# Two-layer graph attention by edge counts, with residual and layer norm

A Trainium2 kernel in Tile, and a series of changes to it. Each change is traced through the code, then its result is given.

`build_counts` turns every edge into a key `dst * N + src`, counts equal keys in rounds of 625 edges on VectorE, and adds the counts into the DRAM `table` with indirect DMAs issued from GpSimd; each round's five scatters wait on the five of the round before, and the first round waits on the fills that zero `table`. `project` builds `kT` and `v` for two heads. `attend` walks 25 row tiles times two heads: `front` loads the count rows `m`, masks absent edges with `gone`, forms scores, row maxima and the count-weighted exponentials `s`, and `back` transposes `s` and multiplies it by `v` in PSUM, one unit behind `front`. Layer 1 runs this twice for four heads and writes `hT`; layer 2 runs it once, accumulates into `y` with the residual, and normalises each row. Tile's tracked dependencies order the on-chip tiles, and manual `DEP` edges order the accesses to `table`.

## The reference

~~~python
import numpy as np
import jax
import jax.numpy as jnp
def _softmax(x, axis=-1):
    return jax.nn.softmax(x, axis=axis)
def _gelu(x):
    return jax.nn.gelu(x, approximate=True)
def _silu(x):
    return jax.nn.silu(x)
def _sigmoid(x):
    return jax.nn.sigmoid(x)
def _layernorm(x, axis=-1, eps=1e-05):
    m = jnp.mean(x, axis=axis, keepdims=True)
    v = jnp.var(x, axis=axis, keepdims=True)
    return (x - m) / jnp.sqrt(v + eps)
def _scatter_add(tgt, idx, src, axis=0):
    return tgt.at[idx].add(src)
def _segment_sum(src, seg, n):
    return jax.ops.segment_sum(src, seg, n)
kernel_name = 'mk_gnn_resnorm_d1_gnn_r16_6e1e0a'
def setup_inputs(seed: int=0):
    np.random.seed(seed)
    _w = jnp.asarray
    def _rec_inputs():
        import jax
        import jax.numpy as jnp
        _gk = jax.random.key(seed)
        x = -0.0008691 + 1 * jax.random.normal(jax.random.fold_in(_gk, 1), (3125, 128), jnp.float32)
        _s = jax.random.randint(jax.random.fold_in(_gk, 2), (50000,), 0, 3125, jnp.int32)
        _d = jax.random.randint(jax.random.fold_in(_gk, 3), (50000,), 0, 3125, jnp.int32)
        _loop = jnp.arange(3125, dtype=jnp.int32)
        src = jnp.concatenate([_s, _d, _loop])
        dst = jnp.concatenate([_d, _s, _loop])
        _o = jnp.argsort(dst, stable=True)
        src = src[_o]
        dst = dst[_o]
        return (x, src, dst)
    x, src, dst = _rec_inputs()
    def _L0_gnn_setup():
        import jax, jax.numpy as jnp
        import numpy as np
        N = 625
        E = 10000
        IN = 128
        H1, C1 = (4, 128)
        H2, C2 = (2, 128)
        def transformer_conv(x, src, dst, Wq, bq, Wk, bk, Wv, bv, Ws, bs, H, C, concat):
            n = x.shape[0]
            q = (x @ Wq + bq).reshape(n, H, C)
            k = (x @ Wk + bk).reshape(n, H, C)
            v = (x @ Wv + bv).reshape(n, H, C)
            alpha = jnp.einsum('ehc,ehc->eh', q[dst], k[src]) / jnp.sqrt(jnp.float32(C))
            amax = jax.ops.segment_max(alpha, dst, num_segments=n)
            amax = jax.lax.stop_gradient(jnp.where(jnp.isfinite(amax), amax, 0.0))
            p = jnp.exp(alpha - amax[dst])
            denom = jax.ops.segment_sum(p, dst, num_segments=n) + 1e-16
            out = jax.ops.segment_sum(p[:, :, None] * v[src], dst, num_segments=n)
            out = out / denom[:, :, None]
            out = out.reshape(n, H * C) if concat else out.mean(axis=1)
            return out + x @ Ws + bs
        key = jax.random.key(seed)
        ks = jax.random.split(key, 20)
        w = lambda k, s: jax.random.normal(k, s, jnp.float32) * 0.02
        inp = {'x': jax.random.normal(ks[0], (N, IN), jnp.float32), 'edge_index': jax.random.randint(ks[1], (2, E), 0, N, jnp.int32), 'Wq1': w(ks[2], (IN, H1 * C1)), 'bq1': w(ks[3], (H1 * C1,)), 'Wk1': w(ks[4], (IN, H1 * C1)), 'bk1': w(ks[5], (H1 * C1,)), 'Wv1': w(ks[6], (IN, H1 * C1)), 'bv1': w(ks[7], (H1 * C1,)), 'Ws1': w(ks[8], (IN, H1 * C1)), 'bs1': w(ks[9], (H1 * C1,)), 'Wq2': w(ks[10], (H1 * C1, H2 * C2)), 'bq2': w(ks[11], (H2 * C2,)), 'Wk2': w(ks[12], (H1 * C1, H2 * C2)), 'bk2': w(ks[13], (H2 * C2,)), 'Wv2': w(ks[14], (H1 * C1, H2 * C2)), 'bv2': w(ks[15], (H2 * C2,)), 'Ws2': w(ks[16], (H1 * C1, C2)), 'bs2': w(ks[17], (C2,))}
        return inp
    _L0_gnn_all = _L0_gnn_setup()
    _L0_gnn_in = {k: v for k, v in _L0_gnn_all.items() if k in ('Wq1', 'bq1', 'Wk1', 'bk1', 'Wv1', 'bv1', 'Ws1', 'bs1', 'Wq2', 'bq2', 'Wk2', 'bk2', 'Wv2', 'bv2', 'Ws2', 'bs2')}
    del _L0_gnn_all
    return {'x': x, 'src': src, 'dst': dst, 'L0_gnn_Wq1': _L0_gnn_in['Wq1'], 'L0_gnn_bq1': _L0_gnn_in['bq1'], 'L0_gnn_Wk1': _L0_gnn_in['Wk1'], 'L0_gnn_bk1': _L0_gnn_in['bk1'], 'L0_gnn_Wv1': _L0_gnn_in['Wv1'], 'L0_gnn_bv1': _L0_gnn_in['bv1'], 'L0_gnn_Ws1': _L0_gnn_in['Ws1'], 'L0_gnn_bs1': _L0_gnn_in['bs1'], 'L0_gnn_Wq2': _L0_gnn_in['Wq2'], 'L0_gnn_bq2': _L0_gnn_in['bq2'], 'L0_gnn_Wk2': _L0_gnn_in['Wk2'], 'L0_gnn_bk2': _L0_gnn_in['bk2'], 'L0_gnn_Wv2': _L0_gnn_in['Wv2'], 'L0_gnn_bv2': _L0_gnn_in['bv2'], 'L0_gnn_Ws2': _L0_gnn_in['Ws2'], 'L0_gnn_bs2': _L0_gnn_in['bs2']}
def reference(x, src, dst, L0_gnn_Wq1, L0_gnn_bq1, L0_gnn_Wk1, L0_gnn_bk1, L0_gnn_Wv1, L0_gnn_bv1, L0_gnn_Ws1, L0_gnn_bs1, L0_gnn_Wq2, L0_gnn_bq2, L0_gnn_Wk2, L0_gnn_bk2, L0_gnn_Wv2, L0_gnn_bv2, L0_gnn_Ws2, L0_gnn_bs2):
    import jax
    import jax.numpy as jnp
    def _L0_gnn_ref(x, edge_index, Wq1, bq1, Wk1, bk1, Wv1, bv1, Ws1, bs1, Wq2, bq2, Wk2, bk2, Wv2, bv2, Ws2, bs2):
        import jax, jax.numpy as jnp
        import numpy as np
        N = 625
        E = 10000
        IN = 128
        H1, C1 = (4, 128)
        H2, C2 = (2, 128)
        def transformer_conv(x, src, dst, Wq, bq, Wk, bk, Wv, bv, Ws, bs, H, C, concat):
            n = x.shape[0]
            q = (x @ Wq + bq).reshape(n, H, C)
            k = (x @ Wk + bk).reshape(n, H, C)
            v = (x @ Wv + bv).reshape(n, H, C)
            alpha = jnp.einsum('ehc,ehc->eh', q[dst], k[src]) / jnp.sqrt(jnp.float32(C))
            amax = jax.ops.segment_max(alpha, dst, num_segments=n)
            amax = jax.lax.stop_gradient(jnp.where(jnp.isfinite(amax), amax, 0.0))
            p = jnp.exp(alpha - amax[dst])
            denom = jax.ops.segment_sum(p, dst, num_segments=n) + 1e-16
            out = jax.ops.segment_sum(p[:, :, None] * v[src], dst, num_segments=n)
            out = out / denom[:, :, None]
            out = out.reshape(n, H * C) if concat else out.mean(axis=1)
            return out + x @ Ws + bs
        src, dst = (edge_index[0], edge_index[1])
        h = transformer_conv(x, src, dst, Wq1, bq1, Wk1, bk1, Wv1, bv1, Ws1, bs1, H1, C1, True)
        h = jax.nn.relu(h)
        out = transformer_conv(h, src, dst, Wq2, bq2, Wk2, bk2, Wv2, bv2, Ws2, bs2, H2, C2, False)
        return out
    edge_index = jnp.stack([src, dst])
    x = _layernorm(x + _L0_gnn_ref(x, edge_index, L0_gnn_Wq1, L0_gnn_bq1, L0_gnn_Wk1, L0_gnn_bk1, L0_gnn_Wv1, L0_gnn_bv1, L0_gnn_Ws1, L0_gnn_bs1, L0_gnn_Wq2, L0_gnn_bq2, L0_gnn_Wk2, L0_gnn_bk2, L0_gnn_Wv2, L0_gnn_bv2, L0_gnn_Ws2, L0_gnn_bs2), axis=-1)
    return x
_drawn_inputs = setup_inputs
def setup_inputs(seed=0):
    import zlib
    import numpy as np
    out = dict(_drawn_inputs(seed))
    spreads = {}
    factors = {'L0_gnn_Wq1': 8.0,
     'L0_gnn_bq1': 8.0,
     'L0_gnn_Wk1': 8.0,
     'L0_gnn_bk1': 64.0,
     'L0_gnn_Wv1': 4.489,
     'L0_gnn_bv1': 7.583,
     'L0_gnn_bs1': 8.0,
     'L0_gnn_Wq2': 8.0,
     'L0_gnn_bq2': 40.597,
     'L0_gnn_Wk2': 8.0,
     'L0_gnn_bk2': 64.0,
     'L0_gnn_bv2': 4.539,
     'L0_gnn_bs2': 2.871}
    for name, (base, spread) in spreads.items():
        noise = np.random.default_rng([zlib.crc32(name.encode()), seed]).standard_normal(out[name].shape)
        drawn = base * np.exp(spread * noise) if base else spread * noise
        out[name] = jnp.asarray(drawn.astype(out[name].dtype))
    for name, factor in factors.items():
        out[name] = (out[name] * factor).astype(out[name].dtype)
    return out
~~~

## The kernel

This version passes the check below.

~~~python
import math
from contextlib import ExitStack
import concourse.bass as bass
import concourse.tile as tile
from concourse import mybir
from concourse.masks import make_identity
from concourse._compat import with_exitstack
F32 = mybir.dt.float32
BF16 = mybir.dt.bfloat16
I32 = mybir.dt.int32
AF = mybir.ActivationFunctionType
ALU = mybir.AluOpType
AX = mybir.AxisListType
DEP = mybir.DependencyInfo(mybir.DependencyClass.Sync, mybir.DependencyReason.DATA)
N = 3125
P = 125
NT = N // P
C = 128
E = 103125
NCOL = E // P
RC = 5
GB = 5
NR = NCOL // RC
RE = RC * P
TABLE = 128 * 76300
ABSENT = -1e30
SCALE = 1.0 / math.sqrt(C)
CHUNKS = [(i * 500, min(500, N - i * 500)) for i in range(7)]
def build_counts(nc, tc, src, dst, table, keyd, ident, psum):
    with ExitStack() as ctx:
        once = ctx.enter_context(tc.tile_pool(name="m_once", bufs=1))
        work = ctx.enter_context(tc.tile_pool(name="m_work", bufs=2))
        zero = once.tile([128, TABLE // 128 // 50], F32, name="zero")
        nc.vector.memset(zero, 0.0)
        size = 128 * zero.shape[1]
        earlier = [
            nc.sync.dma_start(table[i * size:(i + 1) * size, :].rearrange("(p f) o -> p (f o)", p=128), zero)
            for i in range(50)
        ]
        blocks = [(0, 6, P), (6, 7, NCOL - 6 * P)]
        ends = once.tile([P, 2, 7, P], I32, name="ends")
        endf = once.tile([P, 2, 7, P], F32, name="endf")
        keyr = once.tile([P, 7, P], F32, name="keyr")
        for b0, b1, r in blocks:
            e0, e1 = b0 * P * P, min(b1 * P * P, E)
            for i, a in enumerate((dst, src)):
                nc.scalar.dma_start(ends[:r, i, b0:b1, :], a[e0:e1].rearrange("(b r p) -> r b p", r=r, p=P))
            nc.vector.tensor_copy(endf[:r, :, b0:b1, :], ends[:r, :, b0:b1, :])
            nc.vector.scalar_tensor_tensor(keyr[:r, b0:b1, :], endf[:r, 0, b0:b1, :], float(N),
                                           endf[:r, 1, b0:b1, :], op0=ALU.mult, op1=ALU.add)
            nc.scalar.dma_start(keyd[e0:e1].rearrange("(b r p) -> r b p", r=r, p=P), keyr[:r, b0:b1, :])
        keyc = once.tile([P, NCOL], F32, name="keyc")
        for b0, b1, r in blocks:
            for b in range(b0, b1):
                pt = psum.tile([P, 4, P], F32, name="pt")
                nc.tensor.transpose(pt[:, 0, :r], keyr[:r, b, :], ident[:r, :r])
                nc.vector.tensor_copy(keyc[:, b * P:b * P + r], pt[:, 0, :r])
        wide = (2 * RC - 1) * P
        weigh = once.tile([P, wide], F32, name="weigh")
        nc.gpsimd.iota(weigh, pattern=[[1, wide]], base=-(RC - 1) * P, channel_multiplier=-1,
                       allow_small_or_imprecise_dtypes=True)
        nc.vector.tensor_scalar(weigh, weigh, 0.0, 1023.0, op0=ALU.is_lt, op1=ALU.mult)
        nc.vector.tensor_scalar(weigh, weigh, 1.0, None, op0=ALU.add)
        spare = once.tile([P, GB, RC], F32, name="spare")
        nc.gpsimd.iota(spare, pattern=[[0, GB], [P, RC]], base=N * N, channel_multiplier=1,
                       allow_small_or_imprecise_dtypes=True)
        spare = spare.rearrange("p g c -> p (g c)")
        for g in range(0, NR, GB):
            keys = work.tile([128, GB * RE], F32, name="keys")
            nc.sync.dma_start(keys, keyd[g * RE:(g + GB) * RE].partition_broadcast(128))
            found = work.tile([P, GB * RC], F32, name="found")
            for k in range(GB * RC):
                rr, j = divmod(k, RC)
                c = g * RC + k
                same = work.tile([P, RE], F32, name="same")
                nc.vector.scalar_tensor_tensor(
                    same, keys[:P, rr * RE:(rr + 1) * RE], keyc[:, c:c + 1],
                    weigh[:, (RC - 1 - j) * P:(RC - 1 - j) * P + RE],
                    op0=ALU.is_equal, op1=ALU.mult, accum_out=found[:, k:k + 1])
            count = work.tile([P, GB * RC], F32, name="count")
            nc.vector.scalar_tensor_tensor(count, found, 1000.0, found, op0=ALU.is_lt, op1=ALU.mult)
            at = work.tile([P, GB * RC], F32, name="at")
            nc.vector.tensor_sub(at, keyc[:, g * RC:(g + GB) * RC], spare)
            nc.vector.scalar_tensor_tensor(at, found, 1000.0, at, op0=ALU.is_lt, op1=ALU.mult)
            index = work.tile([P, GB * RC], I32, name="index")
            nc.vector.tensor_add(index, at, spare)
            for rr in range(GB):
                now = []
                for j in range(RC):
                    k = rr * RC + j
                    s = nc.gpsimd.indirect_dma_start(
                        out=table, out_offset=bass.IndirectOffsetOnAxis(ap=index[:, k:k + 1], axis=0),
                        in_=count[:, k:k + 1], in_offset=None, compute_op=ALU.add)
                    for o in now:
                        tc.declare_no_dep(s.ins, o.ins, reason="other places of the table")
                    for o in earlier:
                        tc.add_manual_dep(s.ins, o.ins.name, DEP, reason="adds to what that left")
                    now.append(s)
                earlier = now
        return earlier
@with_exitstack
def kernel_body(
    ctx: ExitStack,
    tc: tile.TileContext,
    x: bass.AP, src: bass.AP, dst: bass.AP,
    wq1: bass.AP, bq1: bass.AP, wk1: bass.AP, bk1: bass.AP,
    wv1: bass.AP, bv1: bass.AP, ws1: bass.AP, bs1: bass.AP,
    wq2: bass.AP, bq2: bass.AP, wk2: bass.AP, bk2: bass.AP,
    wv2: bass.AP, bv2: bass.AP, ws2: bass.AP, bs2: bass.AP,
    out: bass.AP,
):
    nc = tc.nc
    dram = ctx.enter_context(tc.tile_pool(name="dram", bufs=1, space=bass.MemoryType.DRAM))
    once = ctx.enter_context(tc.tile_pool(name="once", bufs=1))
    table = dram.tile([TABLE, 1], F32, name="table")
    keyd = dram.tile([E], F32, name="keyd")
    ident = once.tile([128, 128], F32, name="ident")
    make_identity(nc, ident)
    eps = once.tile([P, 1], F32, name="eps")
    nc.vector.memset(eps, 1e-5)
    hT = once.tile([C, 4, N], F32, name="hT")
    kT = once.tile([C, 2, N], F32, name="kT")
    v = once.tile([P, NT, 2, C], F32, name="v")
    bias = once.tile([C, 12], F32, name="bias")
    small = ctx.enter_context(tc.tile_pool(name="small", bufs=3))
    ps_s = ctx.enter_context(tc.tile_pool(name="ps_s", bufs=3, space=bass.MemoryType.PSUM))
    ps_t = ctx.enter_context(tc.tile_pool(name="ps_t", bufs=2, space=bass.MemoryType.PSUM))
    ps_o = ctx.enter_context(tc.tile_pool(name="ps_o", bufs=1, space=bass.MemoryType.PSUM))
    ps_m = ctx.enter_context(tc.tile_pool(name="ps_m", bufs=2, space=bass.MemoryType.PSUM))
    rows = small.tile([12, C], F32, name="rows", bufs=1)
    n = 0
    for b in (bq1, bk1, bq2, bk2):
        h = b.shape[0] // C
        nc.scalar.dma_start(rows[n:n + h, :], b.rearrange("(h c) -> h c", c=C))
        n += h
    pb = ps_m.tile([C, 512], F32, name="pm")
    nc.tensor.transpose(pb[:, :12], rows, ident[:12, :12])
    nc.vector.tensor_copy(bias, pb[:, :12])
    def project(inT, wk, bk, wv, bv, h0):
        nk = len(inT)
        for h in range(2):
            for c0, w in CHUNKS:
                p = ps_s.tile([C, 512], F32, name="ps")
                for i in range(nk):
                    nc.tensor.matmul(p[:, :w], wk[:, i, (h0 + h) * C:(h0 + h + 1) * C], inT[i][:, c0:c0 + w],
                                     start=(i == 0), stop=(i == nk - 1))
                nc.scalar.activation(kT[:, h, c0:c0 + w], p[:, :w], AF.Identity, bias=bk[:, h0 + h:h0 + h + 1])
        for t in range(NT):
            p = ps_s.tile([C, 512], F32, name="ps")
            for i in range(nk):
                nc.tensor.matmul(p[:P, :2 * C], inT[i][:, t * P:(t + 1) * P], wv[:, i, h0 * C:(h0 + 2) * C],
                                 start=(i == 0), stop=(i == nk - 1))
            nc.vector.tensor_add(v[:, t].rearrange("p h c -> p (h c)"), p[:P, :2 * C], bv[:, h0 * C:(h0 + 2) * C])
    def attend(big, inT, wq, bq, h0, finish):
        nk = len(inT)
        state = {}
        def front(t, h):
            if h == 0:
                m = big.tile([P, N], F32, name="m")
                for r0, r1 in ((0, 112), (112, P)):
                    ld = nc.sync.dma_start(
                        m[r0:r1, :],
                        table[(t * P + r0) * N:(t * P + r1) * N, :].rearrange("(p f) o -> p (f o)", p=r1 - r0))
                    for o in counted:
                        tc.add_manual_dep(ld.ins, o.ins.name, DEP, reason="reads the counts")
                gone = big.tile([P, N], BF16, name="gone")
                nc.gpsimd.tensor_scalar(gone, m, 0.0, ABSENT, op0=ALU.is_equal, op1=ALU.mult)
                state["m"], state["gone"] = m, gone
            m, gone = state["m"], state["gone"]
            pq = ps_m.tile([C, 512], F32, name="pm")
            for i in range(nk):
                nc.tensor.matmul(pq[:, :P], wq[:, i, (h0 + h) * C:(h0 + h + 1) * C], inT[i][:, t * P:(t + 1) * P],
                                 start=(i == 0), stop=(i == nk - 1))
            qT = small.tile([C, P], F32, name="qT")
            nc.scalar.activation(qT, pq[:, :P], AF.Identity, bias=bq[:, h0 + h:h0 + h + 1])
            s = big.tile([P, N], F32, name="s")
            tops = small.tile([P, len(CHUNKS)], F32, name="tops")
            for i, (c0, w) in enumerate(CHUNKS):
                p = ps_s.tile([C, 512], F32, name="ps")
                nc.tensor.matmul(p[:P, :w], qT, kT[:, h, c0:c0 + w], start=True, stop=True)
                nc.vector.tensor_tensor_reduce(s[:, c0:c0 + w], p[:P, :w], gone[:, c0:c0 + w], SCALE, -3e38,
                                               op0=ALU.add, op1=ALU.max, accum_out=tops[:, i:i + 1])
            low = small.tile([P, 1], F32, name="low")
            nc.vector.tensor_reduce(low, tops, AX.X, ALU.max, negate=True)
            nc.vector.scalar_tensor_tensor(low, low, 1e28, low, op0=ALU.is_lt, op1=ALU.mult)
            nc.scalar.activation(s, s, AF.Exp, bias=low)
            den = small.tile([P, 1], F32, name="den")
            nc.vector.scalar_tensor_tensor(s, s, 1.0, m, op0=ALU.mult, op1=ALU.mult, accum_out=den)
            nc.vector.tensor_scalar(den, den, 1e-16, None, op0=ALU.add)
            nc.vector.reciprocal(den, den)
            return s, den
        def back(t, h, s, den):
            po = ps_o.tile([P, C], F32, name="po")
            for j0 in range(0, NT, 4):
                js = range(j0, min(j0 + 4, NT))
                pt = ps_t.tile([P, 4, P], F32, name="pt")
                for j in js:
                    nc.tensor.transpose(pt[:, j - j0, :], s[:, j * P:(j + 1) * P], ident[:P, :P])
                st = small.tile([P, 4, P], F32, name="st")
                nc.scalar.copy(st[:, :len(js), :], pt[:, :len(js), :])
                for j in js:
                    nc.tensor.matmul(po, st[:, j - j0, :], v[:, j, h, :], start=(j == 0), stop=(j == NT - 1))
            finish(t, h, po, den)
        units = [(t, h) for t in range(NT) for h in range(2)]
        ready = front(*units[0])
        for i, u in enumerate(units):
            following = front(*units[i + 1]) if i + 1 < len(units) else None
            back(*u, *ready)
            ready = following
    with ExitStack() as layer:
        lp = layer.enter_context(tc.tile_pool(name="layer1", bufs=1))
        w1 = []
        for name, w in (("wq1", wq1), ("wk1", wk1), ("wv1", wv1), ("ws1", ws1)):
            w1.append(lp.tile([C, 1, 4 * C], F32, name=name))
            nc.scalar.dma_start(w1[-1][:, 0, :], w)
        wq, wk, wv, ws = w1
        bv = lp.tile([P, 4 * C], F32, name="bv1")
        nc.scalar.dma_start(bv, bv1.partition_broadcast(P))
        bs = lp.tile([P, 4 * C], F32, name="bs1")
        nc.scalar.dma_start(bs, bs1.partition_broadcast(P))
        xT = lp.tile([C, N], F32, name="xT")
        for t in range(NT):
            xr = small.tile([P, C], F32, name="xr")
            nc.scalar.dma_start(xr, x[t * P:(t + 1) * P, :])
            px = ps_m.tile([C, 512], F32, name="pm")
            nc.tensor.transpose(px[:, :P], xr, ident[:P, :P])
            nc.vector.tensor_copy(xT[:, t * P:(t + 1) * P], px[:, :P])
        for h0 in (0, 2):
            def finish1(t, h, o, den, h0=h0):
                hs = slice((h0 + h) * C, (h0 + h + 1) * C)
                pk = ps_m.tile([C, 512], F32, name="pm")
                nc.tensor.matmul(pk[:P, :C], xT[:, t * P:(t + 1) * P], ws[:, 0, hs], start=True, stop=True)
                hr = small.tile([P, C], F32, name="hr")
                nc.vector.tensor_add(hr, pk[:P, :C], bs[:, hs])
                nc.vector.scalar_tensor_tensor(hr, o, den, hr, op0=ALU.mult, op1=ALU.add)
                ph = ps_m.tile([C, 512], F32, name="pm")
                nc.tensor.transpose(ph[:, :P], hr, ident[:P, :P])
                nc.scalar.activation(hT[:, h0 + h, t * P:(t + 1) * P], ph[:, :P], AF.Relu)
            project([xT], wk, bias[:, 4:8], wv, bv, h0)
            if h0 == 0:
                counted = build_counts(nc, tc, src, dst, table, keyd, ident, ps_t)
                big = layer.enter_context(tc.tile_pool(name="big1", bufs=2))
            attend(big, [xT], wq, bias[:, 0:4], h0, finish1)
    with ExitStack() as layer:
        lp = layer.enter_context(tc.tile_pool(name="layer2", bufs=1))
        w2 = []
        for name, w in (("wk2", wk2), ("wv2", wv2), ("wq2", wq2), ("ws2", ws2)):
            w2.append(lp.tile([C, 4, w.shape[1]], F32, name=name))
            nc.scalar.dma_start(w2[-1], w.rearrange("(i c) f -> c i f", c=C))
        wk, wv, wq, ws = w2
        bv = lp.tile([P, 2 * C], F32, name="bv2")
        nc.scalar.dma_start(bv, bv2.partition_broadcast(P))
        bs = lp.tile([P, C], F32, name="bs2")
        nc.scalar.dma_start(bs, bs2.partition_broadcast(P))
        y = lp.tile([P, NT, C], F32, name="y")
        moments = lp.tile([P, NT, 2], F32, name="moments")
        rstd = lp.tile([P, NT], F32, name="rstd")
        nc.sync.dma_start(y, x.rearrange("(t p) c -> p t c", p=P))
        inT = [hT[:, i, :] for i in range(4)]
        def finish2(t, h, o, den):
            if h == 0:
                pk = ps_m.tile([C, 512], F32, name="pm")
                for i in range(4):
                    nc.tensor.matmul(pk[:P, :C], inT[i][:, t * P:(t + 1) * P], ws[:, i, :],
                                     start=(i == 0), stop=(i == 3))
                nc.vector.tensor_add(y[:, t, :], y[:, t, :], bs)
                nc.vector.tensor_add(y[:, t, :], pk[:P, :C], y[:, t, :])
            nc.vector.tensor_scalar(den, den, 0.5, None, op0=ALU.mult)
            nc.vector.scalar_tensor_tensor(y[:, t, :], o, den, y[:, t, :], op0=ALU.mult, op1=ALU.add)
            if h == 1:
                stats = small.tile([P, 6], F32, name="stats")
                nc.vector.bn_stats(stats, y[:, t, :])
                nc.vector.bn_aggr(moments[:, t, :], stats)
        project(inT, wk, bias[:, 10:12], wv, bv, 0)
        big = layer.enter_context(tc.tile_pool(name="big2", bufs=2))
        attend(big, inT, wq, bias[:, 8:10], 0, finish2)
        nc.scalar.activation(rstd, moments[:, :, 1], AF.Sqrt, bias=eps)
        nc.vector.reciprocal(rstd, rstd)
        for t0 in range(0, NT, 5):
            for t in range(t0, t0 + 5):
                nc.vector.tensor_scalar(y[:, t, :], y[:, t, :], moments[:, t, 0:1], rstd[:, t:t + 1],
                                        op0=ALU.subtract, op1=ALU.mult)
            nc.sync.dma_start(out[t0 * P:(t0 + 5) * P, :].rearrange("(t p) c -> p t c", p=P), y[:, t0:t0 + 5, :])
_INS = ["x", "src", "dst"] + ["L0_gnn_" + a + b for b in "12" for a in ("Wq", "bq", "Wk", "bk", "Wv", "bv", "Ws", "bs")]
_OUT = ((N, C), "float32")
def kernel(**inputs):
    import numpy as np
    import concourse.bacc as bacc
    from concourse.bass_utils import run_bass_kernel_spmd
    nc = bacc.Bacc("TRN2", target_bir_lowering=False, num_devices=1)
    arrays, args = {}, []
    for name in _INS:
        a = np.ascontiguousarray(inputs[name])
        arrays[f"in_{name}_dram"] = a
        args.append(nc.dram_tensor(f"in_{name}_dram", a.shape, mybir.dt.from_np(a.dtype), kind="ExternalInput").ap())
    args.append(nc.dram_tensor("out_dram", _OUT[0], mybir.dt.from_np(np.dtype(_OUT[1])), kind="ExternalOutput").ap())
    with tile.TileContext(nc) as tc:
        kernel_body(tc, *args)
    r = run_bass_kernel_spmd(nc, [arrays], core_ids=[0])
    return r.results[0]["out_dram"]
~~~

## The check

Each version is built for the chip and then run in the instruction-level simulator with its race detector on. The run must end, and the outputs must be finite and agree with the reference within bounds. A version can fail by a data race (a PSUM bank conflict among them), a semaphore race, a deadlock, NaN or inf, wrong values, a read of memory that it has not written, or a refusal by the build. The simulator fills memory that was never written with NaN and refuses most reads of bytes that still belong to an earlier tile. Tile gives a tile its slot at its first write; tiles of one tag take their slots in the order in which the code first writes them, while other ready work may be reordered; a deadlock over slots is found when the kernel is built.

## Change 1, to the kernel above

~~~diff
--- before.py
+++ after.py
@@ -26,16 +26,17 @@
 ABSENT = -1e30
 SCALE = 1.0 / math.sqrt(C)
 CHUNKS = [(i * 500, min(500, N - i * 500)) for i in range(7)]
-def build_counts(nc, tc, src, dst, table, keyd, ident, psum):
+def build_counts(nc, tc, src, dst, table, keyd, ident):
     with ExitStack() as ctx:
         once = ctx.enter_context(tc.tile_pool(name="m_once", bufs=1))
         work = ctx.enter_context(tc.tile_pool(name="m_work", bufs=2))
-        zero = once.tile([128, TABLE // 128 // 50], F32, name="zero")
+        psum = ctx.enter_context(tc.tile_pool(name="m_psum", bufs=2, space=bass.MemoryType.PSUM))
+        zero = once.tile([128, TABLE // 128 // 25], F32, name="zero")
         nc.vector.memset(zero, 0.0)
         size = 128 * zero.shape[1]
         earlier = [
             nc.sync.dma_start(table[i * size:(i + 1) * size, :].rearrange("(p f) o -> p (f o)", p=128), zero)
-            for i in range(50)
+            for i in range(25)
         ]
         blocks = [(0, 6, P), (6, 7, NCOL - 6 * P)]
         ends = once.tile([P, 2, 7, P], I32, name="ends")
@@ -118,11 +119,13 @@
     make_identity(nc, ident)
     eps = once.tile([P, 1], F32, name="eps")
     nc.vector.memset(eps, 1e-5)
+    counted = build_counts(nc, tc, src, dst, table, keyd, ident)
     hT = once.tile([C, 4, N], F32, name="hT")
     kT = once.tile([C, 2, N], F32, name="kT")
     v = once.tile([P, NT, 2, C], F32, name="v")
     bias = once.tile([C, 12], F32, name="bias")
     small = ctx.enter_context(tc.tile_pool(name="small", bufs=3))
+    big = ctx.enter_context(tc.tile_pool(name="big", bufs=2))
     ps_s = ctx.enter_context(tc.tile_pool(name="ps_s", bufs=3, space=bass.MemoryType.PSUM))
     ps_t = ctx.enter_context(tc.tile_pool(name="ps_t", bufs=2, space=bass.MemoryType.PSUM))
     ps_o = ctx.enter_context(tc.tile_pool(name="ps_o", bufs=1, space=bass.MemoryType.PSUM))
@@ -151,7 +154,7 @@
                 nc.tensor.matmul(p[:P, :2 * C], inT[i][:, t * P:(t + 1) * P], wv[:, i, h0 * C:(h0 + 2) * C],
                                  start=(i == 0), stop=(i == nk - 1))
             nc.vector.tensor_add(v[:, t].rearrange("p h c -> p (h c)"), p[:P, :2 * C], bv[:, h0 * C:(h0 + 2) * C])
-    def attend(big, inT, wq, bq, h0, finish):
+    def attend(inT, wq, bq, h0, finish):
         nk = len(inT)
         state = {}
         def front(t, h):
@@ -163,7 +166,7 @@
                         table[(t * P + r0) * N:(t * P + r1) * N, :].rearrange("(p f) o -> p (f o)", p=r1 - r0))
                     for o in counted:
                         tc.add_manual_dep(ld.ins, o.ins.name, DEP, reason="reads the counts")
-                gone = big.tile([P, N], BF16, name="gone")
+                gone = big.tile([P, N], BF16, name="gone", bufs=1)
                 nc.gpsimd.tensor_scalar(gone, m, 0.0, ABSENT, op0=ALU.is_equal, op1=ALU.mult)
                 state["m"], state["gone"] = m, gone
             m, gone = state["m"], state["gone"]
@@ -237,10 +240,7 @@
                 nc.tensor.transpose(ph[:, :P], hr, ident[:P, :P])
                 nc.scalar.activation(hT[:, h0 + h, t * P:(t + 1) * P], ph[:, :P], AF.Relu)
             project([xT], wk, bias[:, 4:8], wv, bv, h0)
-            if h0 == 0:
-                counted = build_counts(nc, tc, src, dst, table, keyd, ident, ps_t)
-                big = layer.enter_context(tc.tile_pool(name="big1", bufs=2))
-            attend(big, [xT], wq, bias[:, 0:4], h0, finish1)
+            attend([xT], wq, bias[:, 0:4], h0, finish1)
     with ExitStack() as layer:
         lp = layer.enter_context(tc.tile_pool(name="layer2", bufs=1))
         w2 = []
@@ -272,8 +272,7 @@
                 nc.vector.bn_stats(stats, y[:, t, :])
                 nc.vector.bn_aggr(moments[:, t, :], stats)
         project(inT, wk, bias[:, 10:12], wv, bv, 0)
-        big = layer.enter_context(tc.tile_pool(name="big2", bufs=2))
-        attend(big, inT, wq, bias[:, 8:10], 0, finish2)
+        attend(inT, wq, bias[:, 8:10], 0, finish2)
         nc.scalar.activation(rstd, moments[:, :, 1], AF.Sqrt, bias=eps)
         nc.vector.reciprocal(rstd, rstd)
         for t0 in range(0, NT, 5):
~~~

The change runs `build_counts` before the attention buffers, with a PSUM pool `m_psum` of its own, clears `table` in 25 wider fills, shares one `big` pool between layers and gives `gone` one slot. Two things are to be checked: whether every read of `gone` for one `t` precedes its next write without a cyclic wait, and whether all pools open at once fit SBUF and PSUM.

`front(t, 0)` writes `gone` with one `nc.gpsimd.tensor_scalar`; `nc.vector.tensor_tensor_reduce` reads it seven times in `front(t, 0)` and seven in `front(t, 1)`. The loop over `units` calls `front(t, 1)` before `front(t + 1, 0)`. The reads also need a `ps` slot, `qT`, and an `s` slot freed by `back` of the unit two earlier, which is called before them. None needs the next `gone`, so its write waits only on reads that can finish.

`m_psum` holds `pt`, 2,000 bytes, in two slots: two banks, given back when `build_counts` returns. After that `ps_s`, `ps_t`, `ps_o` and `ps_m` take 3 + 2 + 1 + 2, exactly eight banks.

Per partition of SBUF, `once` (101,164 bytes), `m_once` (37,608) and `m_work` (30,800) make 169,572. Later `once`, `small` (11,264), `big` (56,250) and `layer2` (28,972) make 197,650. The Trainium skill's page on SBUF gives about 208 KiB usable, 212,992 bytes, so both sets fit. The 25 fills of 390,656 elements cover all 9,766,400 of `table`.

Verdict: it passes the check.

Result: the version passed the check.

## Change 2, on top of change 1

~~~diff
--- before.py
+++ after.py
@@ -12,6 +12,7 @@
 ALU = mybir.AluOpType
 AX = mybir.AxisListType
 DEP = mybir.DependencyInfo(mybir.DependencyClass.Sync, mybir.DependencyReason.DATA)
+ORDER = mybir.DependencyInfo(mybir.DependencyClass.NoSync, mybir.DependencyReason.DATA)
 N = 3125
 P = 125
 NT = N // P
@@ -53,14 +54,15 @@
         keyc = once.tile([P, NCOL], F32, name="keyc")
         for b0, b1, r in blocks:
             for b in range(b0, b1):
-                pt = psum.tile([P, 4, P], F32, name="pt")
-                nc.tensor.transpose(pt[:, 0, :r], keyr[:r, b, :], ident[:r, :r])
-                nc.vector.tensor_copy(keyc[:, b * P:b * P + r], pt[:, 0, :r])
+                pt = psum.tile([P, P], F32, name="m_pt")
+                nc.tensor.transpose(pt[:, :r], keyr[:r, b, :], ident[:r, :r])
+                nc.vector.tensor_copy(keyc[:, b * P:b * P + r], pt[:, :r])
         wide = (2 * RC - 1) * P
+        place = once.tile([P, wide], F32, name="place")
+        nc.gpsimd.iota(place, pattern=[[1, wide]], base=-(RC - 1) * P, channel_multiplier=-1,
+                       allow_small_or_imprecise_dtypes=True)
         weigh = once.tile([P, wide], F32, name="weigh")
-        nc.gpsimd.iota(weigh, pattern=[[1, wide]], base=-(RC - 1) * P, channel_multiplier=-1,
-                       allow_small_or_imprecise_dtypes=True)
-        nc.vector.tensor_scalar(weigh, weigh, 0.0, 1023.0, op0=ALU.is_lt, op1=ALU.mult)
+        nc.vector.tensor_scalar(weigh, place, 0.0, 1023.0, op0=ALU.is_lt, op1=ALU.mult)
         nc.vector.tensor_scalar(weigh, weigh, 1.0, None, op0=ALU.add)
         spare = once.tile([P, GB, RC], F32, name="spare")
         nc.gpsimd.iota(spare, pattern=[[0, GB], [P, RC]], base=N * N, channel_multiplier=1,
~~~

The change gives the key transposes a two-dimensional PSUM tile `m_pt`, writes the iota into a new tile `place` from which `weigh` is computed, and defines a constant `ORDER`. Two things are to be checked: whether the slots of `m_pt` fit the banks free while `m_psum` is open, and whether `weigh` holds the same weights as before with `place` fitting beside it in `m_once`.

`m_pt` is `[P, P]` in F32, 500 bytes, and a PSUM tile is padded to one bank, so its two slots take two banks. `m_psum` is opened by the `ExitStack` of `build_counts`, called before `ps_s`, `ps_t`, `ps_o` and `ps_m` are opened, and is closed on return. Seven transposes pass through the two slots; each is read by one `nc.vector.tensor_copy` over the same `[:, :r]` that the transpose wrote. Two of eight banks suffice, and the later pools take 3 + 2 + 1 + 2 after these are free.

`place` holds column − 500 − partition. The first `tensor_scalar` gives 1023 where that is negative and 0 elsewhere, the second adds 1, so `weigh` is 1024 or 1, the same values as when it overwrote its own iota. Tile orders the GpSimd iota ahead of the VectorE read.

`place` adds 4,500 bytes: `m_once` becomes 42,108, and with `m_work` at 30,800 and `once` at 101,164 the sum is 174,072 of the about 208 KiB usable. The scatters keep their `DEP` edges to all of `earlier`.

Verdict: it passes the check.

Result: the version passed the check.

## Change 3, on top of change 2

~~~diff
--- before.py
+++ after.py
@@ -12,7 +12,6 @@
 ALU = mybir.AluOpType
 AX = mybir.AxisListType
 DEP = mybir.DependencyInfo(mybir.DependencyClass.Sync, mybir.DependencyReason.DATA)
-ORDER = mybir.DependencyInfo(mybir.DependencyClass.NoSync, mybir.DependencyReason.DATA)
 N = 3125
 P = 125
 NT = N // P
@@ -168,7 +167,7 @@
                         table[(t * P + r0) * N:(t * P + r1) * N, :].rearrange("(p f) o -> p (f o)", p=r1 - r0))
                     for o in counted:
                         tc.add_manual_dep(ld.ins, o.ins.name, DEP, reason="reads the counts")
-                gone = big.tile([P, N], BF16, name="gone", bufs=1)
+                gone = big.tile([P, N], BF16, name="gone")
                 nc.gpsimd.tensor_scalar(gone, m, 0.0, ABSENT, op0=ALU.is_equal, op1=ALU.mult)
                 state["m"], state["gone"] = m, gone
             m, gone = state["m"], state["gone"]
~~~

The change lets `gone` take the two slots that are the default of pool `big` and deletes the constant `ORDER`. Two things are to be checked: whether `big` with a second `gone` slot fits SBUF beside `hT`, `kT`, `v`, `small` and the larger of the two layer pools, and whether no remaining line of the kernel names `ORDER`.

`big` holds `m` and `s` at 12,500 bytes per slot and `gone`, in BF16, at 6,250. With two slots each that is 25,000 + 25,000 + 12,500 = 62,500 bytes per partition. `once` takes 101,164, with `hT` 50,000, `kT` 25,000 and `v` 25,600 in it, and `small` takes 11,264. Of the layer pools `layer1` needs 24,788 and `layer2` 28,972, and the two are not open together. `m_once` and `m_work` were closed when `build_counts` returned. The largest sum is 203,900 bytes, under the usable space of about 208 KiB.

The second slot also keeps the order sound: `front(t + 2, 0)` overwrites the slot last read in `front(t, 1)`, which is called two tiles before it and needs nothing from the later tile.

The scatters call `tc.add_manual_dep(s.ins, o.ins.name, DEP, reason="adds to what that left")`, and the loads call `tc.add_manual_dep(ld.ins, o.ins.name, DEP, reason="reads the counts")`. Both pass `DEP`, which is still defined, and `tc.declare_no_dep` takes only two instructions and a reason. Deleting `ORDER` leaves every name resolved.

Verdict: it passes the check.

Result: the version passed the check.

## Change 4, to the kernel above

~~~diff
--- before.py
+++ after.py
@@ -30,12 +30,13 @@
     with ExitStack() as ctx:
         once = ctx.enter_context(tc.tile_pool(name="m_once", bufs=1))
         work = ctx.enter_context(tc.tile_pool(name="m_work", bufs=2))
-        zero = once.tile([128, TABLE // 128 // 50], F32, name="zero")
+        psum = ctx.enter_context(tc.tile_pool(name="m_psum", bufs=2, space=bass.MemoryType.PSUM))
+        zero = once.tile([128, TABLE // 128 // 25], F32, name="zero")
         nc.vector.memset(zero, 0.0)
         size = 128 * zero.shape[1]
         earlier = [
             nc.sync.dma_start(table[i * size:(i + 1) * size, :].rearrange("(p f) o -> p (f o)", p=128), zero)
-            for i in range(50)
+            for i in range(25)
         ]
         blocks = [(0, 6, P), (6, 7, NCOL - 6 * P)]
         ends = once.tile([P, 2, 7, P], I32, name="ends")
~~~

The change opens a PSUM pool `m_psum` inside `build_counts` in place of the one passed in, doubles the width of `zero` and clears `table` in 25 fills. Two things are to be checked: whether the 25 fills cover all of `table` with the wider `zero` fitting SBUF, and whether `m_psum` fits PSUM while `ps_s`, `ps_t`, `ps_o` and `ps_m` are open.

`zero` becomes `[128, 3052]`, so `size` is 390,656 and 25 fills write 9,766,400 elements, which is all of `TABLE`. It takes 12,208 bytes per partition, so `m_once` is 37,608. With `m_work` 30,800, `once` 101,164, `small` 11,264 and `layer1` 24,788, the sum is 205,624 of the about 208 KiB usable. Coverage and SBUF both hold.

`build_counts` is still called inside the `layer1` block, under `if h0 == 0`. By then `kernel_body` has entered `ps_s`, `ps_t`, `ps_o` and `ps_m` on its own `ctx`, and they stay open to its end. `ps` is 512 F32 values, one bank, in three slots; `pt` is 500 values, padded to a bank, in two; `po` takes one; `pm` takes two. That is 3 + 2 + 1 + 2 = 8.

The Trainium skill's page on PSUM gives eight banks of 2 KiB per partition, so none is free. `m_psum`, with `bufs=2`, needs two more banks for its own `pt`. The pool cannot be placed and the build stops there.

Verdict: the build refuses it.

Result: the version was refused by the build.

~~~text
ValueError: Not enough space for pool "m_psum" with 4 kb per partition, max_allocated=0 in MemoryType.PSUM. There was 0 banks left
  Pool allocated at kernel.py:33
  line 299, in kernel: kernel_body(tc, *args)
~~~

## Change 5, to the kernel above

~~~diff
--- before.py
+++ after.py
@@ -52,14 +52,15 @@
         keyc = once.tile([P, NCOL], F32, name="keyc")
         for b0, b1, r in blocks:
             for b in range(b0, b1):
-                pt = psum.tile([P, 4, P], F32, name="pt")
-                nc.tensor.transpose(pt[:, 0, :r], keyr[:r, b, :], ident[:r, :r])
-                nc.vector.tensor_copy(keyc[:, b * P:b * P + r], pt[:, 0, :r])
+                pt = psum.tile([P, P], F32, name="m_pt")
+                nc.tensor.transpose(pt[:, :r], keyr[:r, b, :], ident[:r, :r])
+                nc.vector.tensor_copy(keyc[:, b * P:b * P + r], pt[:, :r])
         wide = (2 * RC - 1) * P
+        place = once.tile([P, wide], F32, name="place")
+        nc.gpsimd.iota(place, pattern=[[1, wide]], base=-(RC - 1) * P, channel_multiplier=-1,
+                       allow_small_or_imprecise_dtypes=True)
         weigh = once.tile([P, wide], F32, name="weigh")
-        nc.gpsimd.iota(weigh, pattern=[[1, wide]], base=-(RC - 1) * P, channel_multiplier=-1,
-                       allow_small_or_imprecise_dtypes=True)
-        nc.vector.tensor_scalar(weigh, weigh, 0.0, 1023.0, op0=ALU.is_lt, op1=ALU.mult)
+        nc.vector.tensor_scalar(weigh, place, 0.0, 1023.0, op0=ALU.is_lt, op1=ALU.mult)
         nc.vector.tensor_scalar(weigh, weigh, 1.0, None, op0=ALU.add)
         spare = once.tile([P, GB, RC], F32, name="spare")
         nc.gpsimd.iota(spare, pattern=[[0, GB], [P, RC]], base=N * N, channel_multiplier=1,
~~~

The change moves the key transposes to a two-dimensional tile tagged `m_pt`, drawn from the pool passed as `psum`, and computes `weigh` from a new iota tile `place`. Two things are to be checked: whether `weigh` holds the same weights with `place` fitting SBUF, and whether `ps_t` can hold `m_pt` as well as `pt` within the banks that `ps_s`, `ps_o` and `ps_m` leave.

`place` holds column − 500 − partition, from the same `iota` arguments that filled `weigh` before. The two `tensor_scalar` operations turn it into 1024 where negative and 1 elsewhere, so the weights are the same. `place` adds 4,500 bytes: `m_once` is 36,004, and with `m_work` 30,800, `once` 101,164, `small` 11,264 and `layer1` 24,788 the sum is 204,020 of the about 208 KiB usable. This place holds.

The caller passes `ps_t` as `psum`, a pool with `bufs=2`. `back` draws `pt`, `[P, 4, P]`, from it, and the key transposes now draw `m_pt`, `[P, P]`. The two names make two tags, and tiles share slots within one tag. Each PSUM slot is padded to a bank, so the 500 bytes of `m_pt` cost as much as the 2,000 of `pt`: two slots for each tag make four banks.

In the order of opening, `ps_s` takes three banks, `ps_t` four and `ps_o` one, which uses all eight. `ps_m` comes last and needs two for `pm`, with none left, so the build refuses that pool.

Verdict: the build refuses it.

Result: the version was refused by the build.

~~~text
ValueError: Not enough space for pool "ps_m" with 4 kb per partition, max_allocated=0 in MemoryType.PSUM. There was 0 banks left
  Pool allocated at kernel.py:130
  line 299, in kernel: kernel_body(tc, *args)
~~~
